# A change to a kernel

A Trainium2 kernel in Tile. Each change is traced through the code before it is run; then its result is given, and at the end why.

## The inputs

The reference program's inputs, by name, type and shape:

~~~text
L0_attn_x: float32 [1, 2048, 128]
L0_attn_w_down_q: float32 [64, 128]
L0_attn_w_down_kv: float32 [64, 128]
L0_attn_w_up_q: float32 [1024, 64]
L0_attn_w_up_k: float32 [1024, 64]
L0_attn_w_up_v: float32 [1024, 64]
L0_attn_w_out: float32 [128, 1024]
L0_attn_ln_scale: float32 [128]
L0_attn_ln_bias: float32 [128]
L0_ffn_Wg: float32 [16, 128]
L0_ffn_W1: float32 [16, 128, 128]
L0_ffn_b1: float32 [16, 128]
L0_ffn_W2: float32 [16, 128, 128]
L0_ffn_b2: float32 [16, 128]
L0_ffn_W3: float32 [16, 128, 128]
L0_ffn_b3: float32 [16, 128]
L1_attn_W_dkv: float32 [128, 32]
L1_attn_W_uk: float32 [32, 512]
L1_attn_W_uv: float32 [32, 512]
L1_attn_W_dq: float32 [128, 64]
L1_attn_W_uq: float32 [64, 512]
L1_attn_W_qr: float32 [64, 256]
L1_attn_W_kr: float32 [128, 32]
L1_attn_W_out: float32 [512, 128]
L1_attn_idx_wq: float32 [128, 256]
L1_attn_idx_wk: float32 [128, 64]
L1_attn_idx_w: float32 [4]
L1_attn_raw_delta: float32 [16]
L1_ffn_t_emb: float32 [4, 128]
L1_ffn_sw1: float32 [128, 256]
L1_ffn_sb1: float32 [256]
L1_ffn_sw3: float32 [128, 256]
L1_ffn_sb3: float32 [256]
L1_ffn_sw2: float32 [256, 128]
L1_ffn_sb2: float32 [128]
L1_ffn_w1: float32 [8, 128, 128]
L1_ffn_b1: float32 [8, 128]
L1_ffn_w2: float32 [8, 128, 128]
L1_ffn_b2: float32 [8, 128]
~~~

## The kernel

This version passes the check below. Parts that the changes do not touch are left out, as marked.

~~~python
from contextlib import ExitStack
import concourse.bass as bass
import concourse.tile as tile
from concourse import bass_utils, mybir
from concourse.masks import make_identity
F32 = mybir.dt.float32
U32 = mybir.dt.uint32
BF16 = mybir.dt.bfloat16
AF = mybir.ActivationFunctionType
ALU = mybir.AluOpType
AX = mybir.AxisListType
PSUM = bass.MemoryType.PSUM
DRAM = bass.MemoryType.DRAM
P = 128
T = 2048
NT = T // P
C = 128
EPS = 1e-5
NH0, DH0 = 16, 64
NE0, NG0 = 16, 4
NH1, RK, LW = 8, 32, 64
DC1 = 32
SCALE1 = (64 + 32) ** -0.5
GONE = -3.39e38
AHEAD = -3.0e38
NK = 80 + 128
NE1 = 8
CHOSEN = [((11 * r) % NE1, (11 * r + 7919) % NE1) for r in range(8)]
NA = 2 * NT + 1
URGENT = 500
PACE = (1.0, 1.1, 1.2, 1.2)
def bcast(ap, axis, n):
    shape = list(ap.shape)
    return ap.unsqueeze(axis).to_broadcast(shape[:axis] + [n] + shape[axis:])
def rsqrt(nc, pool, v, tag):
    shape = list(v.shape)
    g = pool.tile(shape, U32, tag=tag + "g", name=tag + "g")
    r = pool.tile(shape, F32, tag=tag + "r", name=tag + "r")
    w = pool.tile(shape, F32, tag=tag + "w", name=tag + "w")
    nc.vector.tensor_scalar(g, v.bitcast(U32), 1, None, ALU.logical_shift_right)
    nc.vector.tensor_scalar(r.bitcast(U32), g, -1.0, 1597463007.0, ALU.mult, ALU.add)
    for _ in range(4):
        nc.vector.tensor_tensor(w, r, r, ALU.mult)
        nc.vector.scalar_tensor_tensor(w, w, -0.5, v, ALU.mult, ALU.mult)
        nc.vector.scalar_tensor_tensor(r, w, 1.5, r, ALU.add, ALU.mult)
    return r
def layernorm(nc, pool, src, dst, tag):
    nt = src.shape[1]
    st = pool.tile([P, nt, 6], F32, tag=tag + "st", name=tag + "st")
    mv = pool.tile([P, nt, 2], F32, tag=tag + "mv", name=tag + "mv")
    for n in range(nt):
        nc.vector.bn_stats(st[:, n, :], src[:, n, :])
        nc.vector.bn_aggr(mv[:, n, :], st[:, n, :])
    v = pool.tile([P, nt], F32, tag=tag + "v", name=tag + "v")
    nc.vector.tensor_scalar(v, mv[:, :, 1], EPS, None, ALU.add)
    r = rsqrt(nc, pool, v, tag)
    for n in range(nt):
        nc.vector.tensor_scalar(
            dst[:, n, :], src[:, n, :], mv[:, n, 0:1], r[:, n : n + 1], ALU.subtract, ALU.mult
        )
def softplus(nc, pool, out, src, one, tag):
    a = pool.tile(list(out.shape), F32, tag=tag + "a", name=tag + "a", bufs=1)
    nc.scalar.activation(a, src, AF.Abs)
    nc.scalar.activation(a, a, AF.Exp, scale=-1.0)
    nc.scalar.activation(a, a, AF.Ln, bias=one)
    nc.vector.scalar_tensor_tensor(out, src, 0.0, a, ALU.max, ALU.add)
def rotate(nc, eng, pool, out1, out2, mu, cos, sin, tag, bufs=None, keep=None):
    shape = list(mu.shape)
    c = pool.tile(shape, F32, tag=tag + "c", name=tag + "c", bufs=bufs)
    s = pool.tile(shape, F32, tag=tag + "s", name=tag + "s", bufs=bufs)
    first = eng.tensor_tensor(c, mu, bcast(cos, 2, 2), ALU.mult)
    if keep is not None:
        keep(first)
    second = eng.tensor_tensor(s, mu, bcast(sin, 2, 2), ALU.mult)
    if keep is not None:
        keep(second)
    eng.tensor_tensor(out1, c[:, :, 0, :], s[:, :, 1, :], ALU.subtract)
    eng.tensor_tensor(out2, s[:, :, 0, :], c[:, :, 1, :], ALU.add)
class Program:
    def __init__(self, ctx, tc, a, out):
        self.ctx, self.tc, self.nc, self.a, self.out = ctx, tc, tc.nc, a, out
        nc = self.nc
        self.cp = ctx.enter_context(tc.tile_pool(name="const", bufs=1))
        self.dp = ctx.enter_context(tc.tile_pool(name="dram", bufs=1, space=DRAM))
        self.ps_s = ctx.enter_context(tc.tile_pool(name="ps", bufs=5, space=PSUM))
        self.ps_o = ctx.enter_context(tc.tile_pool(name="po", bufs=1, space=PSUM))
        self.ps_x = ctx.enter_context(tc.tile_pool(name="px", bufs=2, space=PSUM))
        self.ident = self.cp.tile([P, P], F32, tag="ident", name="ident")
        make_identity(nc, self.ident)
        self.one = self.cp.tile([P, 1], F32, tag="one", name="one")
        nc.vector.memset(self.one, 1.0)
        self.w = {}
    def load(self, name, shape, pool=None):
        t = (pool or self.cp).tile(shape, F32, tag=name, name=name + "_sb")
        self.nc.sync.dma_start(t, self.a[name])
        self.w[name] = t
        return t
    def bank(self, name):
        return self.ps_s.tile([P, 512], F32, tag="ps", name=name)
    def x(self, name, shape=(P, 4, P), dtype=F32):
        return self.ps_x.tile(list(shape), dtype, tag="x", name=name)
    def transposed(self, src, dst, name):
        pt = self.x(name)
        for j in range(4):
            self.nc.tensor.transpose(pt[:, j, :], src[:, j, :], self.ident)
        self.nc.scalar.copy(dst, pt.rearrange("p a b -> p (a b)"))
    def prologue(self):
        tc, nc, a, ident = self.tc, self.nc, self.a, self.ident
        self.xr = [self.cp.tile([P, 4, C], F32, tag=f"xr{g}", name=f"xr{g}") for g in range(4)]
# ... lines 110 to 112 left out
        wp = self.ctx.enter_context(tc.tile_pool(name="a_w", bufs=1))
        self.keys = ExitStack()
        kp = self.keys.enter_context(tc.tile_pool(name="a_k", bufs=1, side="right"))
        prep = ExitStack()
        pp = prep.enter_context(tc.tile_pool(name="a_prep", bufs=1, side="right"))
        wd = self.load("wd", [P, 256], pp)
        lsb = self.load("lsb", [P, 2], pp)
        self.wk = self.load("wuk", [P, 1024], kp)
        self.cs_k = kp.tile([P, 2, T], F32, tag="csk", name="csk")
        for g in range(4):
            cols = slice(512 * g, 512 * g + 512)
            nc.sync.dma_start(self.cs_k[:, :, cols], a["cs0"][:, :, cols])
        self.wq = self.load("wuq", [P, 1024], wp)
        wv = self.load("wuv", [P, 8, 64], pp)
        wo = self.load("wo", [P, 8, 128], pp)
        self.onesb = wp.tile([P, P], BF16, tag="onesb", name="onesb")
        nc.vector.memset(self.onesb, 1.0)
        self.identb = wp.tile([P, P], BF16, tag="identb", name="identb")
        nc.vector.tensor_copy(self.identb, ident)
        self.msps = []
        for i in range(2):
            msp = wp.tile([P, 4, 2, 64], BF16, tag=f"msp{i}", name=f"msp{i}")
            nc.vector.memset(msp, 0.0)
            self.msps.append(msp)
        hT = pp.tile([P, T], F32, tag="hT", name="hT")
        self.cq = wp.tile([P, T], F32, tag="cqd", name="cqd")
        self.ck = kp.tile([P, T], F32, tag="ckd", name="ckd")
        self.ckv = wp.tile([P, NT, 64], F32, tag="ckv", name="ckv")
        for g in range(4):
            cols = slice(512 * g, 512 * g + 512)
            xn = pp.tile([P, 4, C], F32, tag="xn", name=f"xn{g}", bufs=2)
            layernorm(nc, pp, self.xr[g], xn, "ln0")
            nc.gpsimd.tensor_tensor(self.xr[g], self.xr[g], xn, ALU.add)
            hn = pp.tile([P, 4, C], F32, tag="hn", name=f"hn{g}", bufs=2)
# ... lines 147 to 153 left out
            for i, t in ((0, self.ck), (1, self.cq)):
                ps = self.bank(f"ps_c{g}_{i}")
                nc.tensor.matmul(ps, wd[:, 128 - 128 * i : 256 - 128 * i], hT[:, cols], start=True, stop=True)
                nc.scalar.activation(t[:, cols], ps, AF.Copy, scale=DH0**-0.5 if i else 1.0)
            pc = self.x(f"ps_ckv{g}", [P, 4, 64])
            for j in range(4):
                n = 4 * g + j
                nc.tensor.matmul(pc[:, j, :], hT[:, n * P : n * P + P], wd[:, 128:192], start=True, stop=True)
            nc.scalar.copy(self.ckv[:, 4 * g : 4 * g + 4, :], pc)
        self.wvo = wp.tile([P, 8, C], F32, tag="wvo", name="wvo")
        for par in range(2):
            rows = slice(64 * par, 64 * par + 64)
            for h in range(2):
                pv = self.x(f"ps_vo{par}_{h}")
                for j in range(4):
                    pr = 4 * h + j
                    nc.tensor.matmul(pv[rows, j, :], wv[rows, pr, :], wo[rows, pr, :], start=True, stop=True)
                nc.vector.tensor_copy(self.wvo[rows, 4 * h : 4 * h + 4, :], pv[rows, :, :])
        self.tables(pp)
        prep.close()
        self.kd = [self.dp.tile([P, T], F32, tag=f"kd{pr}", name=f"kd{pr}") for pr in range(8)]
        self.kst = kp
        self.qk = self.ctx.enter_context(tc.tile_pool(name="a_qk", bufs=3))
        self.ep = self.ctx.enter_context(tc.tile_pool(name="a_e", bufs=7))
        self.am = self.ctx.enter_context(tc.tile_pool(name="a_sm", bufs=2))
        self.qs, self.ms, self.mrows, self.pos = {}, {}, {}, {}
        self.rs, self.outs, self.pts, self.kcs, self.csq = {}, {}, {}, {}, {}
    UNITS = [(pr, g) for g in range(4) for pr in range(8)]
    HALVES = (slice(0, 64), slice(64, P))
    def rope(self, pr, which, g):
        nc = self.nc
        cols = slice(512 * g, 512 * g + 512)
        if which == "q":
            src, w = self.cq, self.wq
            if g not in self.csq:
                self.csq[g] = self.qk.tile([P, 2, 512], F32, tag="csq", name=f"csq{g}", bufs=1)
                nc.sync.dma_start(self.csq[g], self.a["cs0"][:, :, cols])
            cs = self.csq[g]
            dst = self.qs[(pr, g)] = self.qk.tile([P, 512], F32, tag="q", name=f"q{pr}_{g}", bufs=4)
        else:
            src, w, cs = self.ck, self.wk, self.cs_k[:, :, cols]
            dst = self.kst.tile([P, 512], F32, tag="kst", name=f"kst{pr}_{g}", bufs=2)
        ps = [self.bank(f"ps_{which}{pr}_{g}_{i}") for i in range(2)]
        for i, rows in enumerate(self.HALVES):
            nc.tensor.matmul(ps[i], w[rows, 128 * pr : 128 * pr + 128], src[rows, cols], start=True, stop=True)
        t = self.ep.tile([P, 2, 512], F32, tag="e", name=f"t_{which}{pr}_{g}")
        for i in range(2):
            nc.vector.tensor_tensor(t[:, i, :], ps[i], cs[:, i, :], ALU.mult)
        nc.gpsimd.tensor_tensor(dst, t[:, 0, :], t[:, 1, :], ALU.add)
        if which == "k":
            nc.sync.dma_start(self.kd[pr][:, cols], dst)
    def keys_of(self, u, c, side):
        pr = self.UNITS[u][0]
        t = self.kcs[(u, c, side)] = self.qk.tile([P, 512], F32, tag="k" + side, name=f"k{side}{u}_{c}")
        self.nc.sync.dma_start(t, self.kd[pr][:, 512 * c : 512 * c + 512])
    def by_query(self, u, i):
        nc = self.nc
        kc, qt = divmod(i, 4)
        if i == 0:
            self.ms[u] = [self.am.tile([P, 4, 4, 2], F32, tag=f"mx{k}", name=f"mx{k}_{u}") for k in range(2)]
        q, k = self.qs[self.UNITS[u]], self.kcs[(u, kc, "a")]
        ps = [self.bank(f"pa{u}_{i}_{h}") for h in range(2)]
# ... lines 216 to 218 left out
        with self.tc.high_priority(URGENT):
            for h in range(2):
                at = (slice(None), qt, kc, slice(h, h + 1))
                nc.vector.tensor_reduce(mx[at], ps[h], axis=AX.X, op=ALU.max, negate=True)
                junk = self.am.tile([P, 512], BF16, tag="junk", name=f"junk{u}_{i}_{h}")
                nc.scalar.activation(junk, ps[h], AF.Exp, bias=mx[at], accum_out=su[at])
    def close(self, u):
        nc = self.nc
        mx, su = self.ms.pop(u)
        m = self.am.tile([P, 4, 2], F32, tag="m", name=f"m{u}")
        r = self.am.tile([P, 4, 2], F32, tag="r", name=f"r{u}")
        f = self.am.tile([P, 4, 4, 2], F32, tag="f", name=f"f{u}")
        rs = self.rs[u] = self.am.tile([P, 4, 2], F32, tag="rs", name=f"rs{u}", bufs=4)
        msp = self.msps[u % 2]
        nc.vector.tensor_reduce(m, mx.rearrange("p q c h -> p q h c"), axis=AX.X, op=ALU.min)
        nc.vector.tensor_copy(msp[:, :, :, 0], m)
        nc.vector.tensor_tensor(r, m, msp[:, :, :, 0], ALU.subtract)
        nc.vector.tensor_copy(msp[:, :, :, 1], r)
        nc.vector.tensor_tensor(msp[:, :, :, 2], r, msp[:, :, :, 1], ALU.subtract)
        nc.vector.tensor_tensor(f, bcast(m, 2, 4), mx, ALU.subtract)
        nc.scalar.activation(f, f, AF.Exp)
        nc.vector.tensor_tensor(f, f, su, ALU.mult)
        nc.vector.tensor_reduce(rs, f.rearrange("p q c h -> p q h c"), axis=AX.X, op=ALU.add)
        nc.vector.reciprocal(rs, rs)
    def turn(self, u):
        nc = self.nc
        pm = self.x(f"pt{u}", dtype=BF16)
        for qt in range(4):
            nc.tensor.transpose(
                pm[:, qt, :], self.msps[u % 2][:, qt, :, :].rearrange("p a b -> p (a b)"), self.identb
            )
        self.mrows[u] = self.am.tile([P, 512], BF16, tag="mrow", name=f"mrow{u}")
        nc.scalar.copy(self.mrows[u], pm.rearrange("p a b -> p (a b)"))
    def by_key(self, u, kb):
# ... lines 253 to 255 left out
        ps = [self.bank(f"pb{u}_{kb}_{h}") for h in range(2)]
# ... lines 257 to 260 left out
        e = self.pts[(u, kb)] = self.ep.tile([P, 2, 512], F32, tag="e", name=f"e{u}_{kb}")
# ... lines 262 to 264 left out
    def mean(self, u, kb):
        nc = self.nc
        if kb == 0:
            self.pos[u] = self.ps_o.tile([P, 512], F32, tag="po", name=f"po{u}")
# ... lines 269 to 273 left out
        if kb == NT - 1:
            o = self.outs[u] = self.am.tile([P, 512], F32, tag="o", name=f"o{u}", bufs=1)
# ... lines 276 to 278 left out
    def project(self, u, h):
        nc = self.nc
        pr, g = self.UNITS[u]
        o, rows = self.outs[u], self.HALVES[h]
        pm = self.x(f"pp{u}_{h}")
        for j in range(4):
            nc.tensor.matmul(pm[:, j, :], o[rows, P * j : P * j + P], self.wvo[rows, pr, :], start=True, stop=True)
        xr = self.xr[g]
        for j in range(4):
            nc.vector.scalar_tensor_tensor(
                xr[:, j, :], pm[:, j, :], self.rs[u][:, j, h : h + 1], xr[:, j, :], ALU.mult, ALU.add
            )
    def run(self):
# ... lines 292 to 295 left out
        NU = len(self.UNITS)
        BEHIND = 5
        for c in range(2):
            self.keys_of(0, c, "a")
        stream, owed, pace = None, 0.0, 0.0
        def advance(us):
            nonlocal stream, owed
            if stream is None:
                return
            owed += us * pace
            while owed > 0 and stream is not None:
                cost = next(stream, None)
                if cost is None:
                    stream = None
                else:
                    owed -= cost
        with self.tc.manual_schedule(engines={mybir.EngineType.SP}):
            for s in range(4 * NU + BEHIND + 5):
# ... lines 314 to 327 left out
                for half in range(2):
                    pair = range(2 * half, 2 * half + 2)
                    for i in pair:
                        if 0 <= ub < NU:
                            self.by_key(ub, 4 * jb + i)
                        advance(1.0)
                    for i in pair:
                        if u < NU:
                            self.by_query(u, 4 * j + i)
                        advance(1.0)
                    if half == 1 and u < NU and j == 3:
                        self.close(u)
                    if half == 1 and j == 0 and 0 <= u - 1 < NU:
                        self.turn(u - 1)
                    for i in pair:
                        if 0 <= um < NU:
                            self.mean(um, 4 * jm + i)
                    advance(2.0)
                    if jm == 1 and 0 <= um - 1 < NU:
                        self.project(um - 1, half)
                if jm == 1 and 0 <= um - 1 < NU:
                    self.outs.pop(um - 1)
                    if um % 8 == 0:
                        if stream is not None:
                            for _ in stream:
                                pass
                        stream, owed, pace = self.follow(um // 8 - 1), 0.0, PACE[um // 8 - 1]
        if stream is not None:
            for _ in stream:
                pass
    def tables(self, pp):
        tc, nc, w = self.tc, self.nc, self.w
        for name, shape in (
            ("wg", [P, NE0]), ("b13", [P, 2, NE0]), ("b2", [P, 512]), ("first4", [P, 4, 4]),
            ("first16", [P, 16, 16]), ("wck", [P, 64]), ("wdq1", [P, 64]), ("iwq", [P, 256]),
            ("iwk", [P, 128]), ("iw", [P, 4]), ("vmask", [P, 2, P]), ("sb", [P, 5]),
            ("eb", [P, 2, 2, 8]),
        ):
            self.load(name, shape)
        for name, shape in (
            ("wuqT", [P, 4, 64]), ("wukT", [P, 4, 32]), ("wuvT", [P, 4, 32]), ("wout", [P, 4, C]),
            ("rd", [P, 16]), ("tab1", [P, 2, NA, 16]), ("smask", [P, 2, 2, NK]),
        ):
            self.load(name, shape, pp)
        self.smask = self.cp.tile([P, 2, 2, NK], BF16, tag="smask_b", name="smask_b")
        nc.vector.tensor_copy(self.smask, w["smask"])
        wq = self.wq1 = self.cp.tile([64, NH1, 64], F32, tag="wq1", name="wq1")
        nc.sync.dma_start(wq[:, :, 32:64], self.a["wqr"])
        self.hb = self.cp.tile([P, NE0 + 2], F32, tag="hb", name="hb")
        nc.vector.tensor_scalar(self.hb[:, 0:NE0], w["b13"][:, 0, :], 0.5, None, ALU.mult)
        nc.vector.tensor_scalar(self.hb[:, NE0:], w["sb"][:, 0:2], 0.5, None, ALU.mult)
        half = self.cp.tile([P, 1], F32, tag="half", name="half")
        nc.vector.tensor_scalar(half, w["sb"][:, 4:5], 0.5, None, ALU.mult)
        self.ob = self.cp.tile([P, 8], F32, tag="ob", name="ob")
        nc.vector.tensor_tensor(self.ob, w["eb"][:, 1, 0, :], w["eb"][:, 1, 1, :], ALU.add)
        nc.vector.tensor_scalar(self.ob, self.ob, 0.25, half, ALU.mult, ALU.add)
        PI = 3.14159265358979
        LIM = 3.141592
        sg = pp.tile([P, 16], F32, tag="sg", name="sg")
        nc.scalar.activation(sg, w["rd"], AF.Sigmoid)
        ar = pp.tile([P, 2, 16], F32, tag="ar", name="ar")
# ... lines 389 to 391 left out
        sd = pp.tile([P, 2, 16], F32, tag="sd", name="sd")
        nc.scalar.activation(sd, ar, AF.Sin)
        cd = pp.tile([P, 16], F32, tag="cd", name="cd")
        nc.vector.tensor_tensor(cd, sd[:, 1, :], sd[:, 1, :], ALU.mult)
        nc.vector.tensor_scalar(cd, cd, -2.0, 1.0, ALU.mult, ALU.add)
        cs = self.cs = self.cp.tile([P, 2, NA, 16], F32, tag="cs", name="cs")
        tab = w["tab1"]
        tt = [pp.tile([P, 2, NA, 16], F32, tag=f"tt{i}", name=f"tt{i}") for i in range(2)]
# ... lines 400 to 406 left out
        wvo = self.wvo1 = self.cp.tile([32, NH1, C], F32, tag="wvo1", name="wvo1")
        for par in range(2):
            rows = slice(64 * par, 64 * par + 64)
            pa = self.x(f"pa{par}", [64, 4, 32])
            for j in range(4):
                nc.tensor.matmul(pa[:, j, :], w["wuqT"][rows, j, :], w["wukT"][rows, j, :], start=True, stop=True)
            nc.vector.tensor_copy(wq.rearrange("p (j b) d -> p j b d", b=2)[:, :, par, 0:32], pa)
            pv = self.x(f"pv{par}", [32, 4, C])
            for j in range(4):
                nc.tensor.matmul(pv[:, j, :], w["wuvT"][rows, j, :], w["wout"][rows, j, :], start=True, stop=True)
            nc.vector.tensor_copy(wvo.rearrange("p (j b) c -> p j b c", b=2)[:, :, par, :], pv)
        self.table = self.dp.tile([T, 64], F32, tag="table", name="table")
        self.kT = self.cp.tile([P, T], F32, tag="kT", name="kT")
        self.kiT = self.cp.tile([P, T], F32, tag="kiT", name="kiT")
    def follow(self, g):
        for stage in (self.experts0, self.attention1, self.experts1):
            with ExitStack() as sc:
                yield from stage(sc, g)
    def weights(self, pool, i, name):
        t = pool.tile([P, 3, P], F32, tag="wx", name=name)
        self.nc.sync.dma_start(t, self.a["wx"][:, i])
        return t
    def experts0(self, sc, g):
        nc, w, xr = self.nc, self.w, self.xr[g]
        sm = sc.enter_context(self.tc.tile_pool(name="b_sm", bufs=1, side="right"))
        hp = sc.enter_context(self.tc.tile_pool(name="b_h", bufs=2, side="right"))
        wp = sc.enter_context(self.tc.tile_pool(name="b_w", bufs=4, side="right"))
        wx = [self.weights(wp, e, f"wb{g}_{e}") for e in range(2)]
        xn = sm.tile([P, 4, C], F32, tag="xn", name=f"xn1_{g}")
        layernorm(nc, sm, xr, xn, "ln1")
        yield 5.0
        xT = sm.tile([P, 512], F32, tag="xT", name=f"xT1_{g}")
        self.transposed(xn, xT, f"pt1_{g}")
        yield 2.0
        pg = self.x(f"pg{g}", [P, 4, NE0])
        for j in range(4):
            nc.tensor.matmul(pg[:, j, :], xT[:, j * P : j * P + P], w["wg"], start=True, stop=True)
        s = sm.tile([P, 4, NE0], F32, tag="s", name=f"gs{g}")
        nc.vector.tensor_scalar(s, pg, -87.0, None, ALU.max)
        nc.scalar.activation(s, s, AF.Exp, scale=-1.0)
        yield 2.0
        nc.vector.tensor_scalar(s, s, 1.0, None, ALU.add)
        nc.vector.reciprocal(s, s)
        def below(v, n, first, k, tag):
            shape = [P, 4, n, n]
            gt = sm.tile(shape, F32, tag="gt", name=f"gt{tag}{g}")
            eq = sm.tile(shape, F32, tag="eq", name=f"eq{tag}{g}")
            nc.vector.tensor_tensor(gt, bcast(v, 2, n), bcast(v, 3, n), ALU.is_gt)
            nc.vector.tensor_tensor(eq, bcast(v, 2, n), bcast(v, 3, n), ALU.is_equal)
            ff = bcast(first.rearrange("p a b -> p (a b)"), 1, 4)
            e2 = eq.rearrange("p t a b -> p t (a b)")
            nc.vector.tensor_tensor(e2, e2, ff, ALU.mult)
            nc.vector.tensor_tensor(gt, gt, eq, ALU.add)
            rank = sm.tile([P, 4, n], F32, tag="rank" + tag, name=f"rank{tag}{g}")
            nc.vector.tensor_reduce(rank, gt, axis=AX.X, op=ALU.add)
            nc.vector.tensor_scalar(rank, rank, float(k) - 0.5, None, ALU.is_lt)
            return rank
        gm = sm.tile([P, 4, NG0], F32, tag="gm", name=f"gm{g}")
        sg = s.rearrange("p t (g e) -> p t g e", g=NG0)
# ... lines 466 to 468 left out
        goff = sm.tile([P, 4, NG0], F32, tag="goff", name=f"goff{g}")
        nc.vector.tensor_scalar(goff, gsel, 1.0, None, ALU.subtract)
        ms = sm.tile([P, 4, NE0], F32, tag="ms", name=f"ms{g}")
        msg = ms.rearrange("p t (g e) -> p t g e", g=NG0)
        nc.vector.tensor_tensor(msg, sg, bcast(gsel, 3, 4), ALU.mult)
        nc.vector.tensor_tensor(msg, msg, bcast(goff, 3, 4), ALU.add)
        esel = below(ms, NE0, w["first16"], 4, "e")
        yield 7.0
        we = sm.tile([P, 4, 32], F32, tag="we", name=f"we{g}")
        wh = sm.tile([P, 4, NE0], F32, tag="wh", name=f"wh{g}")
        nc.vector.memset(we, 0.0)
        nc.vector.tensor_tensor(we[:, :, 0:NE0], s, esel, ALU.mult)
        ws = sm.tile([P, 4], F32, tag="ws", name=f"ws{g}")
        wr = sm.tile([P, 4], F32, tag="wr", name=f"wr{g}")
        nc.vector.tensor_reduce(ws, we[:, :, 0:NE0], axis=AX.X, op=ALU.add)
        nc.vector.reciprocal(wr, ws)
        nc.vector.tensor_scalar(wr, wr, 2.5, None, ALU.mult)
        nc.vector.tensor_tensor(we[:, :, 0:NE0], we[:, :, 0:NE0], bcast(wr, 2, NE0), ALU.mult)
        nc.vector.tensor_scalar(wh, we[:, :, 0:NE0], 0.5, None, ALU.mult)
        yield 2.0
        pt = self.x(f"ptw{g}", [P, P])
        nc.tensor.transpose(pt, we.rearrange("p a b -> p (a b)"), self.ident)
        wt = sm.tile([P, P], F32, tag="wt", name=f"wt{g}")
        nc.scalar.copy(wt, pt)
        yield 1.0
        pb = self.x(f"pb2_{g}")
        nc.tensor.matmul(pb.rearrange("p a b -> p (a b)"), wt, w["b2"], start=True, stop=True)
        nc.vector.tensor_tensor(xr, xr, pb, ALU.add)
        yield 1.5
        hs = {}
        for e in range(NE0 + 1):
            if e < NE0:
                if e + 2 < NE0:
                    wx.append(self.weights(wp, e + 2, f"wb{g}_{e + 2}"))
                hs[e] = self.hidden(hp, wx[e], xT, w["b13"][:, 0, e : e + 1], self.hb[:, e : e + 1], w["b13"][:, 1, e : e + 1], f"b{g}_{e}")
                yield 2.0
            if e > 0:
                h = hs.pop(e - 1)
                py = self.x(f"py{g}_{e}")
                for j in range(4):
                    nc.tensor.matmul(py[:, j, :], h[:, j * P : j * P + P], wx[e - 1][:, 2, :], start=True, stop=True)
                yield 1.0
                for j in range(4):
# ... lines 512 to 515 left out
    def hidden(self, pool, wx, xT, b1, hb1, b3, name):
        nc = self.nc
        p1, p3 = self.x("p1" + name, [P, 512]), self.x("p3" + name, [P, 512])
        nc.tensor.matmul(p1, wx[:, 0, :], xT, start=True, stop=True)
        nc.tensor.matmul(p3, wx[:, 1, :], xT, start=True, stop=True)
        th = pool.tile([P, 512], F32, tag="th", name="th" + name)
        z = pool.tile([P, 512], F32, tag="z", name="z" + name)
        nc.scalar.activation(th, p1, AF.Tanh, scale=0.5, bias=hb1)
        nc.scalar.activation(z, p1, AF.Identity, bias=b1)
        h = pool.tile([P, 512], F32, tag="h", name="h" + name)
        nc.vector.scalar_tensor_tensor(h, th, 1.0, z, ALU.add, ALU.mult)
        nc.vector.scalar_tensor_tensor(h, p3, b3, h, ALU.add, ALU.mult)
        return h
    def attention1(self, sc, g):
# ... lines 530 to 532 left out
        st = sc.enter_context(tc.tile_pool(name="c_st", bufs=1, side="right"))
        cols = slice(512 * g, 512 * g + 512)
        cqT = st.tile([64, 512], F32, tag="cqT", name=f"cqT1_{g}")
        qiT = [st.tile([P, 512], F32, tag=f"qiT{i}", name=f"qiT{g}_{i}") for i in range(2)]
        with ExitStack() as prep:
            pp = prep.enter_context(tc.tile_pool(name="c_prep", bufs=1, side="right"))
            xn = pp.tile([P, 4, C], F32, tag="xn", name=f"xn2_{g}")
            layernorm(nc, pp, xr, xn, "ln2")
            yield 5.0
            xT = pp.tile([P, 512], F32, tag="xT", name=f"xT2_{g}")
# ... lines 543 to 547 left out
            kg = pp.tile([P, 4, 64], F32, tag="kg", name=f"kg{g}")
# ... lines 549 to 554 left out
            ):
                m = 64 if i == 3 else P
                pm = self.x(f"pm1_{g}_{i}", [P, 512])
                nc.tensor.matmul(pm[:m, :], wt, xT, start=True, stop=True)
                o, s = dst, pm[:m, :]
                if i in (1, 2):
# ... lines 561 to 564 left out
            kl = pp.tile([P, 4, 2, 64], F32, tag="kl", name=f"kl{g}")
# ... lines 566 to 576 left out
            nc.scalar.copy(kT[:, cols], pt.rearrange("p a b -> p (a b)"))
            yield 1.0
        sm = sc.enter_context(tc.tile_pool(name="c_sm", bufs=2, side="right"))
        gathers = []
        def pay(us):
            for _ in range(min(len(gathers), max(1, round(us / 1.8)))):
                gathers.pop(0)()
            return us
        def index_scores(n):
            width = 64 + 128 * n
            q = slice(P * (n % 4), P * (n % 4) + P)
            v = sm.tile([P, T - 64], F32, tag="v", name=f"v{n}", bufs=1)
            for lo in range(0, width, 512):
                hi = min(lo + 512, width)
                for h in range(4):
                    rows = slice(64 * (h % 2), 64 * (h % 2) + 64)
                    pi = self.x(f"pi{n}_{lo}_{h}", [P, 512])
                    nc.tensor.matmul(pi[:, : hi - lo], qiT[h // 2][rows, q], kiT[rows, lo:hi], start=True, stop=True)
                    if h == 0:
                        nc.vector.tensor_scalar(v[:, lo:hi], pi[:, : hi - lo], 0.0, w["iw"][:, 0:1], ALU.max, ALU.mult)
                    else:
                        rl = sm.tile([P, 512], F32, tag="rl", name=f"rl{n}_{lo}_{h}")
                        nc.scalar.activation(rl[:, : hi - lo], pi[:, : hi - lo], AF.Relu)
                        nc.vector.scalar_tensor_tensor(
                            v[:, lo:hi], rl[:, : hi - lo], w["iw"][:, h : h + 1], v[:, lo:hi], ALU.mult, ALU.add
                        )
                    if h % 2 == 1:
                        yield pay(2.0)
            vmask = w["vmask"]
            if n == 0:
                nc.vector.tensor_tensor(v[:, 0:64], v[:, 0:64], vmask[:, 1, 0:64], ALU.min)
                nc.vector.tensor_copy(v[:, 64:128], vmask[:, 1, 64:128])
                width = P
            else:
                nc.vector.tensor_tensor(v[:, width - P : width], v[:, width - P : width], vmask[:, 0, :], ALU.min)
            self.v = v[:, 0:width]
        def choose(n):
            v = self.v
            us = v.shape[1] / 950 + 0.1
            ix = sm.tile([P, RK], U32, tag="ix", name=f"ix{n}")
            ixT = sm.tile([P, RK], U32, tag="ixT", name=f"ixT{n}")
            kv = sm.tile([P, RK, 64], F32, tag="kv", name=f"kv{n}")
            for r in range(RK // 8):
                m8 = sm.tile([P, 8], F32, tag="m8", name=f"m8_{n}_{r}")
                nc.vector.max(m8, v)
                yield pay(us)
                nc.vector.max_index(ix[:, 8 * r : 8 * r + 8], m8, v)
                yield pay(us)
                if r < RK // 8 - 1:
                    nc.vector.match_replace(v, m8, v, GONE)
                    yield pay(us)
            nc.vector.transpose(ixT, ix)
            def gather(g):
                def go():
                    tc.keep_in_program_order(
                        nc.gpsimd.indirect_dma_start(
                            out=kv[:, 2 * (g % 16) + g // 16, :], out_offset=None, in_=table[0 : P * (n + 1), :],
                            in_offset=bass.IndirectOffsetOnAxis(ap=ixT[:, g : g + 1], axis=0),
                        )
                    )
                return go
            assert not gathers
            gathers.extend(gather(g) for g in range(32))
            cl = sm.tile([80, 8, 32], F32, tag="cl", name=f"cl{n}", bufs=2)
            for i in range(8):
                lo = max(n * P + 16 * i - 64, 0)
                nc.sync.dma_start(cl[:, i, :], table[lo : lo + 80, 0:32])
            self.kv, self.cl = kv, cl
        def queries(n):
            pq = self.x(f"pq{n}", [P, NH1, 64])
            q = slice(P * (n % 4), P * (n % 4) + P)
            nc.tensor.matmul(
                pq.rearrange("p a b -> p (a b)"), cqT[:, q], self.wq1.rearrange("p a b -> p (a b)"),
                start=True, stop=True,
            )
            qq = [
                sm.tile([P, 1024], F32, tag="w4", name=f"qq{n}_{i}").rearrange("p (h b d) -> p h b d", h=NH1, b=2)
                for i in range(2)
            ]
            mu = sm.tile([P, NH1, 32], F32, tag="mu", name=f"mu{n}", bufs=1)
            for i in range(2):
                nc.scalar.copy(qq[i][:, :, 0, 0:32], pq[:, :, 0:32])
            softplus(nc, sm, mu, pq[:, :, 32:64], self.one, "spq")
            yield pay(3.0)
            m4 = mu.rearrange("p h (a b) -> p h a b", a=2)
            for i, at in ((0, n), (1, NT + n)):
                q = qq[i][:, :, 0, :]
                rotate(
                    nc, nc.vector, sm, q[:, :, 32:48], q[:, :, 48:64], m4,
                    bcast(cs[:, 0, at, :], 1, NH1), bcast(cs[:, 1, at, :], 1, NH1), "rq", 1,
                )
                nc.scalar.copy(qq[i][:, :, 1, :], q)
                yield pay(1.5)
            qT = []
            for i in range(2):
                t = sm.tile([P, P, NH1], F32, tag=f"qT{i}", name=f"qT{n}_{i}", bufs=1)
                for h in range(2):
                    pt = self.x(f"ptq{n}_{i}_{h}")
                    for j in range(4):
                        nc.tensor.transpose(
                            pt[:, j, :], qq[i][:, 4 * h + j, :, :].rearrange("p a b -> p (a b)"), ident
                        )
                    nc.scalar.copy(t[:, :, 4 * h : 4 * h + 4], pt.rearrange("p h q -> p q h"))
                    yield pay(1.0)
                qT.append(t.rearrange("p q h -> p (q h)"))
            self.qT = qT
        def attend(n, kv, cl, qs, ql):
            for i in range(2):
                half = kv[:, 16 * i : 16 * i + 16, 32:64]
                rotate(
                    nc, nc.vector, sm, half[:, :, 0:16], half[:, :, 16:32],
                    half.rearrange("p r (a b) -> p r a b", a=2),
                    bcast(cs[:, 0, 2 * NT, :], 1, 16), bcast(cs[:, 1, 2 * NT, :], 1, 16), "rg", 1,
                    tc.keep_in_program_order,
                )
                yield pay(2.0)
            kr = sm.tile([P, 16, P], F32, tag="w8", name=f"kr{n}", bufs=1)
            for q in range(4):
                pt = self.x(f"ptr{n}_{q}")
                for j in range(4):
                    s = 2 * (4 * q + j)
                    nc.tensor.transpose(pt[:, j, :], kv[:, s : s + 2, :].rearrange("p a b -> p (a b)"), ident)
                nc.scalar.copy(kr[:, 4 * q : 4 * q + 4, :], pt)
                yield pay(0.8)
            e = sm.tile([P, 8, NK], F32, tag="e1", name=f"e1_{n}", bufs=1)
            mx = sm.tile([P, 8], F32, tag="mx", name=f"mx1_{n}")
            su = sm.tile([P, 8], F32, tag="su", name=f"su1_{n}")
            ri = sm.tile([P, 8], F32, tag="ri", name=f"ri1_{n}")
            for b in range(4):
# ... lines 706 to 712 left out
                for c in range(2):
                    i = 2 * b + c
                    lo = max(n * P + 16 * i - 64, 0)
                    nc.tensor.matmul(
                        pl[:, c, 0:80], ql[rows, i * P : i * P + P], kT[rows, lo : lo + 80], start=False, stop=False
                    )
                for c in range(2):
                    for j in range(4):
                        gr = 4 * (2 * b + c) + j
                        nc.tensor.matmul(
                            pl[32 * j : 32 * j + 32, c, 80:NK], qs[rows, 32 * gr : 32 * gr + 32],
                            kr[rows, gr % 16, :], start=False, stop=(c == 1),
                        )
                yield pay(1.0)
                m2 = mx[:, 2 * b : 2 * b + 2]
                nc.vector.tensor_reduce(m2, pl, axis=AX.X, op=ALU.max)
                nc.vector.tensor_scalar(m2, m2, -SCALE1, None, ALU.mult)
                for c in range(2):
                    i = 2 * b + c
                    nc.scalar.activation(
                        e[:, i, :], pl[:, c, :], AF.Exp, scale=SCALE1, bias=mx[:, i : i + 1],
                        accum_out=su[:, i : i + 1],
                    )
                yield pay(1.5)
            nc.vector.reciprocal(ri, su)
            nc.vector.tensor_tensor(e, e, bcast(ri, 2, NK), ALU.mult)
            yield pay(2.0)
            eT = sm.tile([P, 16, P], F32, tag="w8", name=f"eT{n}", bufs=1).rearrange("p (k i) q -> p k i q", k=2)
            for k, (lo, hi) in enumerate(((0, 80), (80, NK))):
                for h in range(2):
                    pt = self.x(f"pte{n}_{k}_{h}")
                    for j in range(4):
                        nc.tensor.transpose(pt[: hi - lo, j, :], e[:, 4 * h + j, lo:hi], ident)
                    nc.scalar.copy(eT[: hi - lo, k, 4 * h : 4 * h + 4, :], pt[: hi - lo])
                    yield pay(0.8)
            po = self.x(f"po1_{n}", [P, 2, P])
            for c in range(2):
                for q in range(4):
                    i = 2 * q + c
                    nc.tensor.matmul(
                        po[32 * q : 32 * q + 32, c, :], cl[:, i, :], eT[0:80, 0, i, :], start=True, stop=False
                    )
                for j in range(4):
                    for q in range(4):
                        i = 2 * q + c
                        gr = 4 * i + j
                        nc.tensor.matmul(
                            po[32 * q : 32 * q + 32, c, 32 * j : 32 * j + 32], kv[:, 2 * (gr % 16) + gr // 16, 0:32],
                            eT[:, 1, i, 32 * j : 32 * j + 32], start=False, stop=(j == 3),
                        )
                yield pay(1.0)
            lt = sm.tile([P, 1024], F32, tag="w4", name=f"lt{n}")[0:32].rearrange("p (h q) -> p h q", h=NH1)
            for q in range(4):
                nc.scalar.copy(
                    lt[:, :, 32 * q : 32 * q + 32],
                    po[32 * q : 32 * q + 32].rearrange("p c (t h) -> p h (c t)", h=NH1),
                )
            yield pay(1.5)
            pj = self.x(f"pj{n}", [P, C])
            for h in range(NH1):
                nc.tensor.matmul(pj, lt[:, h, :], self.wvo1[:, h, :], start=(h == 0), stop=(h == NH1 - 1))
            nc.vector.tensor_tensor(xr[:, n % 4, :], xr[:, n % 4, :], pj, ALU.add)
            yield pay(2.0)
        pending = None
        for n in range(4 * g, 4 * g + 4):
            yield from index_scores(n)
            while gathers:
                yield pay(1.8)
            yield from choose(n)
            if pending is not None:
                yield from attend(*pending)
            yield from queries(n)
            pending = (n, self.kv, self.cl, *self.qT)
        while gathers:
            yield pay(1.8)
        yield from attend(*pending)
    def experts1(self, sc, g):
        nc, w, xr = self.nc, self.w, self.xr[g]
        sm = sc.enter_context(self.tc.tile_pool(name="d_sm", bufs=1, side="right"))
        wp = sc.enter_context(self.tc.tile_pool(name="d_w", bufs=10, side="right"))
        wx = [self.weights(wp, NE0 + i, f"wd{g}_{i}") for i in range(10)]
        xn = sm.tile([P, 4, C], F32, tag="xn", name=f"xn3_{g}")
        layernorm(nc, sm, xr, xn, "ln3")
        yield 5.0
        xT = sm.tile([P, 8, 64], F32, tag="xT", name=f"xT3_{g}")
        pt = self.x(f"pt3_{g}")
        for j in range(4):
            nc.tensor.transpose(pt[:, j, :], xn[:, j, :], self.ident)
        nc.scalar.copy(
            xT.rearrange("p r j -> p j r"), pt.rearrange("p a b -> p (a b)").rearrange("p (j r) -> p j r", r=8)
        )
        xf = xT.rearrange("p r j -> p (r j)")
        yield 2.0
        hs = []
        for m in range(2):
            hs.append(
                self.hidden(
                    sm, wx[m], xf, w["sb"][:, m : m + 1], self.hb[:, NE0 + m : NE0 + m + 1],
                    w["sb"][:, 2 + m : 3 + m], f"d{g}_{m}",
                )
            )
            yield 3.0
        he = []
        for k in range(2):
            ph = self.x(f"ph{g}_{k}", [P, 8, 64])
            for r in range(8):
                nc.tensor.matmul(ph[:, r, :], wx[2 + CHOSEN[r][k]][:, 0, :], xT[:, r, :], start=True, stop=True)
            t = sm.tile([P, 8, 64], F32, tag=f"ge{k}", name=f"ge{g}_{k}")
            nc.vector.tensor_tensor(t, ph, bcast(w["eb"][:, 0, k, :], 2, 64), ALU.add)
            nc.scalar.activation(t, t, AF.Gelu)
            he.append(t)
            yield 3.0
        py = self.x(f"pyd{g}", [P, 8, 64])
        for m in range(2):
            nc.tensor.matmul(
                py.rearrange("p r j -> p (r j)"), wx[m][:, 2, :], hs[m], start=(m == 0), stop=False
            )
        for r in range(8):
            for k in range(2):
                nc.tensor.matmul(
                    py[:, r, :], wx[2 + CHOSEN[r][k]][:, 1, :], he[k][:, r, :], start=False,
                    stop=(r == 7 and k == 1),
                )
        yT = sm.tile([P, 64, 8], F32, tag="yT", name=f"yT{g}")
        nc.vector.scalar_tensor_tensor(
            yT.rearrange("p j r -> p r j"), py, 0.25, bcast(self.ob, 2, 64), ALU.mult, ALU.add
        )
        yield 4.0
        yf = yT.rearrange("p j r -> p (j r)")
        pt = self.x(f"pty{g}")
        for j in range(4):
            nc.tensor.transpose(pt[:, j, :], yf[:, j * P : j * P + P], self.ident)
        o = sm.tile([P, 4, C], F32, tag="o", name=f"o{g}")
        nc.vector.tensor_tensor(o, xr, pt, ALU.add)
        nc.sync.dma_start(self.out.rearrange("(n p) c -> p n c", p=P)[:, 4 * g : 4 * g + 4, :], o)
        yield 3.0
def tile_kernel(tc, a, out):
    with ExitStack() as ctx:
        Program(ctx, tc, a, out).run()
def layouts(i):
# ... lines 853 to 871 left out
    c["cs0"] = np.tile(np.stack([cs, sg], axis=1), (2, 1, 1)).astype(f)
    c["wg"] = i["L0_ffn_Wg"].T
    wx = np.zeros((P, NE0 + 2 + NE1, 3, 128), f)
# ... lines 875 to 888 left out
        before = (np.arange(n)[None, :] < np.arange(n)[:, None]).astype(f)
# ... lines 890 to 892 left out
    def pairs(m):
        return m.reshape(4, P, m.shape[1]).transpose(1, 0, 2)
# ... lines 895 to 905 left out
    first = np.maximum(t - (LW - 1), 0)
    at = np.concatenate(
        [
            t.reshape(NT, P).T,
            (t + first).reshape(NT, P).T,
            (LW + np.arange(P) % RK)[:, None],
        ],
# ... lines 913 to 919 left out
    first = np.where(j < 64, np.where(j <= q - 64, -GONE, GONE), np.where(j > q, AHEAD, GONE))
# ... lines 921 to 939 left out
def kernel(**inputs):
# ... lines 941 to 946 left out
    aps = {
        k: nc.dram_tensor(f"in_{k}", v.shape, mybir.dt.from_np(v.dtype), kind="ExternalInput").ap()
        for k, v in arrays.items()
    }
    out = nc.dram_tensor("out_0", (T, C), F32, kind="ExternalOutput").ap()
# ... lines 952 to 956 left out
~~~

## The check

Each version is built for the chip and then run in the instruction-level simulator with its race detector on. The run must end, and the outputs must be finite and agree with the reference within bounds. A version can fail by a data race, a semaphore race, a deadlock, NaN or inf, wrong values, a read of memory that it has not written, or a refusal by the build. The simulator fills memory that was never written with NaN and refuses most reads of bytes that still belong to an earlier tile. Tile gives a tile its slot at its first write; tiles of one tag take their slots in the order in which the code first writes them, while other ready work may be reordered; a deadlock over slots is found when the kernel is built. The race detector takes semaphore waits and drains, with what follows from them, as order. Queue order serves between TensorE's matmuls and transposes, except in the row-tile case below; on another engine it does not order a compute instruction's write after an earlier compute instruction's read, whatever the distance. It also counts as data races, when nothing orders them, two engines on one PSUM bank and 32-partition quadrant, reads included; two matmuls from different row tiles of one tiling mode into one bank and quadrant; and two Pool instructions in which different Q7 cores both read or both write the same 16 partitions, the cores being counted from each operand's start partition. A wait on an engine's compute instruction covers its earlier compute instructions. Most reads of SBUF or PSUM bytes last written under another tensor's name are refused, padding included.

## Change 1, to the kernel above

~~~diff
--- before.py
+++ after.py
@@ -1,3 +1,4 @@
+import itertools
 from contextlib import ExitStack
 import concourse.bass as bass
 import concourse.tile as tile
@@ -85,6 +86,9 @@
         self.ps_s = ctx.enter_context(tc.tile_pool(name="ps", bufs=5, space=PSUM))
         self.ps_o = ctx.enter_context(tc.tile_pool(name="po", bufs=1, space=PSUM))
         self.ps_x = ctx.enter_context(tc.tile_pool(name="px", bufs=2, space=PSUM))
+        s, o, x = (self.ps_s, "ps"), (self.ps_o, "po"), (self.ps_x, "x")
+        self.all_banks = itertools.cycle((s, x, s, o, s, x, s, s))
+        self.alone = False
         self.ident = self.cp.tile([P, P], F32, tag="ident", name="ident")
         make_identity(nc, self.ident)
         self.one = self.cp.tile([P, 1], F32, tag="one", name="one")
@@ -98,7 +102,10 @@
     def bank(self, name):
         return self.ps_s.tile([P, 512], F32, tag="ps", name=name)
     def x(self, name, shape=(P, 4, P), dtype=F32):
-        return self.ps_x.tile(list(shape), dtype, tag="x", name=name)
+        pool, tag = self.ps_x, "x"
+        if self.alone:
+            pool, tag = next(self.all_banks)
+        return pool.tile(list(shape), dtype, tag=tag, name=name)
     def transposed(self, src, dst, name):
         pt = self.x(name)
         for j in range(4):
@@ -173,9 +180,10 @@
         prep.close()
         self.kd = [self.dp.tile([P, T], F32, tag=f"kd{pr}", name=f"kd{pr}") for pr in range(8)]
         self.kst = kp
-        self.qk = self.ctx.enter_context(tc.tile_pool(name="a_qk", bufs=3))
-        self.ep = self.ctx.enter_context(tc.tile_pool(name="a_e", bufs=7))
-        self.am = self.ctx.enter_context(tc.tile_pool(name="a_sm", bufs=2))
+        self.first = ExitStack()
+        self.qk = self.first.enter_context(tc.tile_pool(name="a_qk", bufs=3))
+        self.ep = self.first.enter_context(tc.tile_pool(name="a_e", bufs=7))
+        self.am = self.first.enter_context(tc.tile_pool(name="a_sm", bufs=2))
         self.qs, self.ms, self.mrows, self.pos = {}, {}, {}, {}
         self.rs, self.outs, self.pts, self.kcs, self.csq = {}, {}, {}, {}, {}
     UNITS = [(pr, g) for g in range(4) for pr in range(8)]
@@ -351,10 +359,13 @@
                         if stream is not None:
                             for _ in stream:
                                 pass
-                        stream, owed, pace = self.follow(um // 8 - 1), 0.0, PACE[um // 8 - 1]
-        if stream is not None:
-            for _ in stream:
-                pass
+                        stream, owed = None, 0.0
+                        if um < NU:
+                            stream, pace = self.follow(um // 8 - 1), PACE[um // 8 - 1]
+        self.first.close()
+        self.alone = True
+        for _ in self.follow(3):
+            pass
     def tables(self, pp):
         tc, nc, w = self.tc, self.nc, self.w
         for name, shape in (
@@ -429,15 +440,23 @@
     def experts0(self, sc, g):
         nc, w, xr = self.nc, self.w, self.xr[g]
         sm = sc.enter_context(self.tc.tile_pool(name="b_sm", bufs=1, side="right"))
-        hp = sc.enter_context(self.tc.tile_pool(name="b_h", bufs=2, side="right"))
-        wp = sc.enter_context(self.tc.tile_pool(name="b_w", bufs=4, side="right"))
-        wx = [self.weights(wp, e, f"wb{g}_{e}") for e in range(2)]
+        ahead = 4 if self.alone else 0
+        hp = sc.enter_context(self.tc.tile_pool(name="b_h", bufs=2 + ahead, side="right"))
+        wp = sc.enter_context(self.tc.tile_pool(name="b_w", bufs=4 + ahead, side="right"))
+        wx = [self.weights(wp, e, f"wb{g}_{e}") for e in range(2 + ahead)]
         xn = sm.tile([P, 4, C], F32, tag="xn", name=f"xn1_{g}")
         layernorm(nc, sm, xr, xn, "ln1")
         yield 5.0
         xT = sm.tile([P, 512], F32, tag="xT", name=f"xT1_{g}")
         self.transposed(xn, xT, f"pt1_{g}")
         yield 2.0
+        def hidden(e):
+            hs[e] = self.hidden(
+                hp, wx[e], xT, w["b13"][:, 0, e : e + 1], self.hb[:, e : e + 1], w["b13"][:, 1, e : e + 1], f"b{g}_{e}"
+            )
+        hs = {}
+        for e in range(ahead):
+            hidden(e)
         pg = self.x(f"pg{g}", [P, 4, NE0])
         for j in range(4):
             nc.tensor.matmul(pg[:, j, :], xT[:, j * P : j * P + P], w["wg"], start=True, stop=True)
@@ -495,12 +514,11 @@
         nc.tensor.matmul(pb.rearrange("p a b -> p (a b)"), wt, w["b2"], start=True, stop=True)
         nc.vector.tensor_tensor(xr, xr, pb, ALU.add)
         yield 1.5
-        hs = {}
         for e in range(NE0 + 1):
-            if e < NE0:
-                if e + 2 < NE0:
-                    wx.append(self.weights(wp, e + 2, f"wb{g}_{e + 2}"))
-                hs[e] = self.hidden(hp, wx[e], xT, w["b13"][:, 0, e : e + 1], self.hb[:, e : e + 1], w["b13"][:, 1, e : e + 1], f"b{g}_{e}")
+            if e + ahead < NE0:
+                if e + ahead + 2 < NE0:
+                    wx.append(self.weights(wp, e + ahead + 2, f"wb{g}_{e + ahead + 2}"))
+                hidden(e + ahead)
                 yield 2.0
             if e > 0:
                 h = hs.pop(e - 1)
@@ -577,7 +595,7 @@
             nc.scalar.copy(kT[:, cols], pt.rearrange("p a b -> p (a b)"))
             yield 1.0
         sm = sc.enter_context(tc.tile_pool(name="c_sm", bufs=2, side="right"))
-        gathers = []
+        gathers, vs, chosen, qTs = [], {}, {}, {}
         def pay(us):
             for _ in range(min(len(gathers), max(1, round(us / 1.8)))):
                 gathers.pop(0)()
@@ -585,7 +603,7 @@
         def index_scores(n):
             width = 64 + 128 * n
             q = slice(P * (n % 4), P * (n % 4) + P)
-            v = sm.tile([P, T - 64], F32, tag="v", name=f"v{n}", bufs=1)
+            v = sm.tile([P, T - 64], F32, tag="v", name=f"v{n}", bufs=2 if self.alone else 1)
             for lo in range(0, width, 512):
                 hi = min(lo + 512, width)
                 for h in range(4):
@@ -609,13 +627,13 @@
                 width = P
             else:
                 nc.vector.tensor_tensor(v[:, width - P : width], v[:, width - P : width], vmask[:, 0, :], ALU.min)
-            self.v = v[:, 0:width]
+            vs[n] = v[:, 0:width]
         def choose(n):
-            v = self.v
+            v = vs.pop(n)
             us = v.shape[1] / 950 + 0.1
             ix = sm.tile([P, RK], U32, tag="ix", name=f"ix{n}")
             ixT = sm.tile([P, RK], U32, tag="ixT", name=f"ixT{n}")
-            kv = sm.tile([P, RK, 64], F32, tag="kv", name=f"kv{n}")
+            kv = sm.tile([P, RK, 64], F32, tag="kv", name=f"kv{n}", bufs=3 if self.alone else 2)
             for r in range(RK // 8):
                 m8 = sm.tile([P, 8], F32, tag="m8", name=f"m8_{n}_{r}")
                 nc.vector.max(m8, v)
@@ -637,11 +655,11 @@
                 return go
             assert not gathers
             gathers.extend(gather(g) for g in range(32))
-            cl = sm.tile([80, 8, 32], F32, tag="cl", name=f"cl{n}", bufs=2)
+            cl = sm.tile([80, 8, 32], F32, tag="cl", name=f"cl{n}", bufs=4 if self.alone else 2)
             for i in range(8):
                 lo = max(n * P + 16 * i - 64, 0)
                 nc.sync.dma_start(cl[:, i, :], table[lo : lo + 80, 0:32])
-            self.kv, self.cl = kv, cl
+            chosen[n] = kv, cl
         def queries(n):
             pq = self.x(f"pq{n}", [P, NH1, 64])
             q = slice(P * (n % 4), P * (n % 4) + P)
@@ -669,7 +687,7 @@
                 yield pay(1.5)
             qT = []
             for i in range(2):
-                t = sm.tile([P, P, NH1], F32, tag=f"qT{i}", name=f"qT{n}_{i}", bufs=1)
+                t = sm.tile([P, P, NH1], F32, tag=f"qT{i}", name=f"qT{n}_{i}", bufs=3 if self.alone else 1)
                 for h in range(2):
                     pt = self.x(f"ptq{n}_{i}_{h}")
                     for j in range(4):
@@ -679,8 +697,9 @@
                     nc.scalar.copy(t[:, :, 4 * h : 4 * h + 4], pt.rearrange("p h q -> p q h"))
                     yield pay(1.0)
                 qT.append(t.rearrange("p q h -> p (q h)"))
-            self.qT = qT
-        def attend(n, kv, cl, qs, ql):
+            qTs[n] = qT
+        def attend(n):
+            (kv, cl), (qs, ql) = chosen.pop(n), qTs.pop(n)
             for i in range(2):
                 half = kv[:, 16 * i : 16 * i + 16, 32:64]
                 rotate(
@@ -735,7 +754,11 @@
                     )
                 yield pay(1.5)
             nc.vector.reciprocal(ri, su)
-            nc.vector.tensor_tensor(e, e, bcast(ri, 2, NK), ALU.mult)
+            if self.alone:
+                for i in range(8):
+                    nc.scalar.activation(e[:, i, :], e[:, i, :], AF.Copy, scale=ri[:, i : i + 1])
+            else:
+                nc.vector.tensor_tensor(e, e, bcast(ri, 2, NK), ALU.mult)
             yield pay(2.0)
             eT = sm.tile([P, 16, P], F32, tag="w8", name=f"eT{n}", bufs=1).rearrange("p (k i) q -> p k i q", k=2)
             for k, (lo, hi) in enumerate(((0, 80), (80, NK))):
@@ -773,19 +796,40 @@
                 nc.tensor.matmul(pj, lt[:, h, :], self.wvo1[:, h, :], start=(h == 0), stop=(h == NH1 - 1))
             nc.vector.tensor_tensor(xr[:, n % 4, :], xr[:, n % 4, :], pj, ALU.add)
             yield pay(2.0)
-        pending = None
-        for n in range(4 * g, 4 * g + 4):
-            yield from index_scores(n)
+        def flush():
             while gathers:
                 yield pay(1.8)
-            yield from choose(n)
-            if pending is not None:
-                yield from attend(*pending)
-            yield from queries(n)
-            pending = (n, self.kv, self.cl, *self.qT)
-        while gathers:
-            yield pay(1.8)
-        yield from attend(*pending)
+        def beside(first, *others):
+            rest = itertools.chain(*others)
+            for us in first:
+                yield us
+                yield next(rest, 0.0)
+            yield from rest
+        n = 4 * g
+        if self.alone:
+            yield from index_scores(n)
+            yield from beside(choose(n), index_scores(n + 1))
+            yield from flush()
+            yield from beside(choose(n + 1), index_scores(n + 2), queries(n))
+            yield from flush()
+            yield from beside(choose(n + 2), index_scores(n + 3), queries(n + 1))
+            yield from flush()
+            yield from beside(choose(n + 3), queries(n + 2), attend(n))
+            yield from flush()
+            yield from attend(n + 1)
+            yield from queries(n + 3)
+            yield from attend(n + 2)
+            yield from attend(n + 3)
+            return
+        for m in range(n, n + 4):
+            yield from index_scores(m)
+            yield from flush()
+            yield from choose(m)
+            if m > n:
+                yield from attend(m - 1)
+            yield from queries(m)
+        yield from flush()
+        yield from attend(n + 3)
     def experts1(self, sc, g):
         nc, w, xr = self.nc, self.w, self.xr[g]
         sm = sc.enter_context(self.tc.tile_pool(name="d_sm", bufs=1, side="right"))
~~~

### Trace

1. Hunks in order.
 - `itertools` is imported. `all_banks` cycles `(s, x, s, o, s, x, s, s)` over tags ps, x, po, and `alone` starts False.
 - `x()` picks its pool and tag from that cycle when alone.
 - `a_qk`, `a_e`, `a_sm` move to a `first` stack.
 - `run` no longer starts `follow(3)` at um = 32. It closes `first`, sets `alone` and exhausts `follow(3)`.
 - `experts0` gets `ahead` = 4 when alone: h bufs 6, weight bufs 8, and hidden layers hoisted above the gate.
 - `attention1` stores results in the dicts `vs`, `chosen`, `qTs`. Alone, the bufs are v 2, kv 3, cl 4, qT 3.
 - The scaling of `e` moves to ScalarE when alone.
 - `beside` and `flush` interleave generators in a new order for the last group.

2. `run`. At um = 32, `um % 8 == 0` still drains stream 2, then sets `stream` to None, and `um < NU` is 32 < 32, false. Later `advance` calls return at `stream is None`. The old code built `follow(3)` at that same visit, after `project(31, ...)` for both halves, so group 3 of `xr` is complete before the new call. For um = 8, 16, 24 the new code starts groups 0, 1, 2 with PACE[0..2]. How um is computed is left out; the diff leaves it alone.

3. Does closing `first` break the stack or leave a tile in use? The three pools were entered after `a_w` on the default side, and the group pools use `side="right"`, so the printed lines show them on top of their side. The last printed users are `by_*`, `mean`, `project`, `close` and `turn`, all traced before the close. Space reuse then waits for those accessors through Tile's releases.

4. Space. Freed per partition: q 4×2048, csq 4096, ka and kb 6×2048, e 7×4096, which is 53,248 bytes before `a_sm` is counted. Added in `attention1`: v 7,936, kv 8,192, cl 2,048, qT 2×2×4,096 = 16,384, together 34,560. Added in `experts0`: th, z, h 4×3×2,048 = 24,576 and wx 4×1,536 = 6,144, together 30,720. The two stages are not open together, and each is below what was freed.

5. PSUM. One cycle of eight requests uses ps five times, x twice, po once, which equals bufs 5, 2, 1. So request k shares a tag with request k+8. The largest tile is [P,4,128] fp32 = 2,048 bytes, one bank; the only BF16 request, `turn`, precedes `alone`. How many are live? `hidden` holds p1 and p3; `attend` holds one pl, pt or po at a time. In `beside`, `choose` asks for no PSUM tile and the others are chained one after another, so two such users never mix. Old code lived with two banks, so eight cannot cycle. Reuse by a new name waits for the old readers, which waited for the old matmuls; that also orders the row tiles.

6. Written bits. The Trainium skill's PSUM page says a `first_mm` matmul clears bits over the whole bank of the quadrants it writes, and only bits. Groups that clear first are therefore indifferent to which bank they receive. `po` runs each (q, c) group with `start=True` and finishes c = 0 before c = 1 starts, as printed. The opening matmul of `pl` is left out, and the diff does not alter it.

7. `experts0`, alone. Up front: weights 0..5, hidden 0..3. Trip e = 0: weights 6, hidden 4. Trip e = 1: weights 7, hidden 5, then h0 and wx[0] are used; live h are 0..5 = 6, live wx are 0..7 = 8. Trip e = 5: h 4..9, wx 4..11, again 6 and 8. Trip e = 9: weights 15 is the last; e = 11: hidden 15; e = 12..16 only pop. Every count equals its bufs, and each reuse needs only a reader from an earlier trip. With `ahead` 0 the indices are the old ones. The hoisted hidden layers read xT, b13 and hb, written earlier.

8. `beside` order, n = 12. `choose` yields 3+3+3+2 = 11 times. Widths 1728, 1856, 1984 each make 4 chunks, so `index_scores(13..15)` yield 8 each; `queries` yields 1+2+4 = 7. `vs[13]` is set by the end of the first `beside`, before `choose(13)` pops it. `qTs[12]` is set in the second, before `attend(12)` pops it in the fourth. A `flush` stands before each later `choose`, so `assert not gathers` holds. v14 takes v12's slot after `choose(12)` ended; v15 takes v13's likewise. qT 12, 13, 14 fill three slots; `queries(15)` follows `attend(12)`. cl has four slots for four tiles.

9. kv has three slots and four tiles. When is kv15 first written? In the fourth `beside`, the 11 steps beside `choose(15)` cover `queries(14)` (7) and four yields of `attend(12)`: both rotations and kr blocks 0 and 1. Then `choose` appends 32 gathers, and the following `pay` calls in `attend(12)` begin to issue them. They need kv12's slot while kr blocks 2 and 3 and the `po` matmuls, which read kv12, come later in the code. This is a reversed order that the old code did not have.

10. Does step 9 close a cycle? The gathers wait for kv12's readers. Those remaining readers are on TensorE: `transpose(pt[:, j, :], kv[...])` and the `po` matmuls with `kv[:, 2 * (gr % 16) + gr // 16, 0:32]`. Their inputs are kr, e, eT, cl12, qT12 and PSUM banks, none of which needs a gather of 15. Among the instructions marked `keep_in_program_order` are the gathers and the first two multiplies of each rotation in `attend`; both rotations of `attend(12)` were already traced in steps 8 to 9 of the `beside`, before the first gather of 15. The next marked ones belong to `attend(13)`, after `flush`. On GpSimd nothing of `attend(12)` stands behind the gathers, since `rotate` gets `nc.vector`. Other ready work may overtake a gather that waits for its slot, so the readers proceed and release it. The exact strength of `keep_in_program_order` is not printed; as a chain among marked instructions it forms no loop.

11. Shared single-slot tags: w8 takes kr12, eT12, kr13 in sequence; w4 takes qq14 twice, lt12, lt13, qq15, lt14, each after its predecessor's last reader in the code. `attend(13)` precedes `queries(15)`, so no reversal occurs there.

12. New scaling: `activation(e[:, i, :], e[:, i, :], AF.Copy, scale=ri[:, i : i + 1])`. The skill's ScalarE page allows scale as a per-partition [128,1] operand. SBUF in and out, fp32, shapes [P,208]. ri is written by `reciprocal` under its own name, and Tile orders the cross-engine read. It computes the same product as the broadcast multiply.

13. Weighing. No certain fault appears. The riskiest new access is the kv15 gather into kv12's slot before kv12's last reads are traced; it closes because those reads are TensorE work independent of the gathers and the `attend(12)` rotations precede them. Residual risk is a build deadlock if the marked ordering is stricter than a chain. The forecast is a pass.

Verdict before the run: it passes the check (chance of passing: 80 in 100).

### Result

The version passed the check. It also gave the right result on a Trainium2 chip.

## Why change 1 passed

A near version deadlocked:

~~~text
DeadlockException: Deadlock detected!
Tile qT13_0_22031 (needed by I-22037, InstTensorCopy from kernel.py::697) is waiting for a slot of tag 'qT0' of pool 'c_sm' (bufs=1); all of that tag's slots are held by qT12_0_21781.
Tile qT13_1_22050 (needed by I-22056, InstTensorCopy from kernel.py::697) is waiting for a slot of tag 'qT1' of pool 'c_sm' (bufs=1); all of that tag's slots are held by qT12_1_21800.
Tile ptr12_0_22235 (needed by I-22236, InstMatmult from kernel.py::717) is waiting for a slot of tag 'ps' of pool 'ps' (bufs=5); all of that tag's slots are held by ptq13_0_1_22041, ptq13_1_1_22060, ptq14_0_0_22189, ptq14_0_1_22196, ptq14_1_0_22204.
[cut]
~~~

From that version to this one:

~~~diff
--- before.py
+++ after.py
@@ -688,5 +688,5 @@
             qT = []
             for i in range(2):
-                t = sm.tile([P, P, NH1], F32, tag=f"qT{i}", name=f"qT{n}_{i}", bufs=1)
+                t = sm.tile([P, P, NH1], F32, tag=f"qT{i}", name=f"qT{n}_{i}", bufs=3 if self.alone else 1)
                 for h in range(2):
                     pt = self.x(f"ptq{n}_{i}_{h}")
~~~

The easiest break was queries running ahead of the attention that frees its results. Alone, `queries(n + 1)` and `queries(n + 2)` are traced before `attend(n)` is finished: `beside(choose(n + 3), queries(n + 2), attend(n))`. So qT12, qT13 and qT14 are all alive before qT12 has its last reader in `attend(12)`. `bufs=3 if self.alone else 1` gives them three slots per tag, and `queries(15)` comes after `attend(12)`.

The near version differs only there, with `bufs=1`. Its message says qT13_0 and qT13_1 wait for the slots held by qT12. The copies into qT13 empty the banks ptq13_0_1 and ptq13_1_1; with three ptq14 banks they hold all five slots of tag `ps`. ptr12, in `attend(12)`, waits for one of those, and without `attend(12)` qT12 is never released.

The rule, from the message and the check: a tile's slot returns only after its last reader, and tiles of one tag are first written in code order. In the passing kernel before the change `bufs=1` sufficed, because `attend(*pending)` was traced before `queries(n)`. The near version yields no program. This version also gave the right result on the chip.

The trace in hindsight. The forecast was right. Step 8 decided it: "qT 12, 13, 14 fill three slots; `queries(15)` follows `attend(12)`". Step 5 is false in "Old code lived with two banks, so eight cannot cycle": the near version had the same eight banks and did cycle, through the qT slots. Its "so two such users never mix" is false too, for the schedule: the message has banks of `queries(13)` and `queries(14)` held at once while `attend(12)` waits for one. Step 9 is false in "kr blocks 2 and 3 ... come later": block 2 is traced before the first `pay` issues a gather, so only block 3 and the `po` matmuls follow. Step 11 is false in "single-slot tags" for w4, which takes the pool's two slots. Step 13's doubt over the kv15 gathers and step 10's over the marked order are settled by the pass. Step 2 leans on left-out lines for um, step 6 for the opening `pl` matmul.

To carry over. When a change lets a producer run several steps ahead of its consumer, count the tiles of each tag alive before the first consumer's last read, and check that waiting producers cannot hold all banks the consumer needs.
